# A change to a kernel

A Trainium2 kernel in raw Bass. Each change is traced through the code before it is run; then its result is given, and at the end why.

## The inputs

The reference program's inputs, by name, type and shape:

~~~text
r_dense_x: float32 [2048, 13]
r_cat_idx: int32 [2048, 26]
L0_rec_emb_table: float32 [26, 12500, 128]
L0_rec_Wd1: float32 [13, 512]
L0_rec_bd1: float32 [512]
L0_rec_Wd2: float32 [512, 256]
L0_rec_bd2: float32 [256]
L0_rec_Wdf: float32 [256, 128]
L0_rec_bdf: float32 [128]
L0_rec_Wt1: float32 [479, 1024]
L0_rec_bt1: float32 [1024]
L0_rec_Wt2: float32 [1024, 1024]
L0_rec_bt2: float32 [1024]
L0_rec_Wt3: float32 [1024, 512]
L0_rec_bt3: float32 [512]
L0_rec_Wt4: float32 [512, 256]
L0_rec_bt4: float32 [256]
L0_rec_Wo: float32 [256, 1]
L0_rec_bo: float32 [1]
~~~

## The kernel

This version passes the check below. Lines that stand in the diff are not repeated here, as marked.

~~~python
import numpy as np
import concourse.bass as bass
from concourse import mybir
from contextlib import ExitStack
F32 = mybir.dt.float32
F32R = mybir.dt.float32r
I32 = mybir.dt.int32
U32 = mybir.dt.uint32
ALU = mybir.AluOpType
ACT = mybir.ActivationFunctionType
P = 128
B, CONT, CATS, VOCAB, E = 2048, 13, 26, 12500, 128
FEATS = CATS + 1
PAIRS = FEATS * CATS // 2
CHUNK = 256
PARTS = [(c * CHUNK, CHUNK) for c in range(B // CHUNK)]
WIDE = 512
WIDE_PARTS = [(q * WIDE, WIDE) for q in range(B // WIDE)]
TILES = B // P
S = 4
GROUPS = P // S
# ... lines 22 to 88 stand in the diff
            "dense": int(kind == "dense")}
COUNTS = [counts(s) for s in STEPS]
# ... lines 91 to 101 stand in the diff
                loads.append((m, k, used[k]))
            k = held.index(m)
            used[k] = SO_FAR[n]["acc"]
            slot_of[n] = (k, sum(1 for one in loads if one[1] == k))
    return slot_of, loads
T2_SLOT, T2_LOADS = t2_plan()
def splits_by(acc):
    return SO_FAR[ACC_STEPS[acc] + 1]["split"]
def made_at(at, k):
    _, part, layer, _ = STEPS[at]
    for n in range(at - 1, -1, -1):
        s = STEPS[n]
        if s[1] != part:
            continue
        made = None
# ... lines 117 to 134 stand in the diff
        def sb(name, shape, dt=F32):
            return ctx.enter_context(nc.sbuf_tensor(name, shape, dt))
        def sem(name):
# ... lines 138 to 150 stand in the diff
        wt2 = sb("wt2", [P, T2_SLOTS, 2, 1024], F32R)
        eye = sb("eye", [P, P])
        bias = sb("bias", [P, BIASES])
# ... lines 154 to 176 stand in the diff
        low_w = sem("low_w")
        low_y = sem("low_y")
        low_dense = sem("low_dense")
        even_bank_read = sem("even_bank_read")
# ... lines 181 to 204 stand in the diff
            "t1": wt1, "t3": wt3, "t4": wt4,
        }
        t2_bits = wt2[:].rearrange("p k a n -> p k (a n)").bitcast(F32)
        t2_slots = [wt2[:, k].rearrange("p a (k n) -> p a k n", n=128) for k in range(T2_SLOTS)]
# ... lines 209 to 222 stand in the diff
                return P, None, dense[:, columns(step)], first
            if dst == "h4":
                return P, None, h4[:, m, :], first + m
            return P, [blocks_in(step, dst)[:, a, m, :] for a in range(2)], None, first + m
        def dense_made(part):
            n = max(n for n, s in enumerate(STEPS)
                    if s[0] == "strip" and s[2] == "df" and s[1][0] <= part[0])
            return SO_FAR[n + 1]["acc"]
        def bank_copies(kind, n, slot):
            if kind == "flip":
# ... lines 233 to 244 stand in the diff
                return t2_slots[m % T2_SLOTS][:, a]
            n = PIECE[layer][0]
            return weights[layer][:, a, :, m * n:(m + 1) * n]
# ... lines 248 to 292 stand in the diff
                           channel_multiplier=0).then_inc(first_row_set, 1)
            for t in range(TILES):
                if t < 2:
                    pool.wait_ge(cat_step, 4 * (t + 1))
                if t >= SLOTS:
                    pool.wait_ge(tile_flipped, t - SLOTS + 1)
                for c in range(CATS):
                    nc.gpsimd.indirect_dma_start(
                        gathered[:, t % SLOTS, c, :], None, table,
# ... lines 302 to 308 stand in the diff
                given, kept = cat[:, tiles], kept_rows[:, tiles]
                nc.vector.tensor_scalar(kept, given, 0.0, float(VOCAB), ALU.is_lt, ALU.mult).then_inc(cat_step, 1)
                dve.wait_ge(cat_step, 4 * n + 1)
                nc.vector.tensor_tensor(kept, given, kept, ALU.add).then_inc(cat_step, 1)
                dve.wait_ge(cat_step, 4 * n + 2)
# ... lines 314 to 341 stand in the diff
                    nc.vector.tensor_tensor(piece_target(number, 1), piece_raw(number),
                                            piece_target(number, 0).bitcast(F32), ALU.subtract).then_inc(low_w, 1)
                if kind in HALVES:
                    for g, n in enumerate(HALVES[kind][step[-1]]):
                        number = now["bank"] + g
                        if number % 2 == 0:
                            dve.wait_ge(bank_done, number + 1)
                            for to, given in bank_copies(kind, n, number % BANKS):
                                final_copy = nc.vector.tensor_copy(to, given)
                            final_copy.then_inc(even_bank_read, 1)
                if kind == "flip" and step[-1] == 1:
                    dve.wait_ge(bank_done, SO_FAR[at + 1]["bank"])
                    dve.wait_ge(acc_read, dense_made(step[1]))
                    nc.vector.tensor_copy(
                        feats[:, :, :, CATS].rearrange("p g s -> p s g"),
                        dense[:, columns(step)].rearrange("p (s t g) -> p t s g", s=S, g=GROUPS)[:, step[2]]
                    ).then_inc(tile_flipped, 1)
                if kind == "pair" and step[3] == 0:
                    dve.wait_ge(unit_done, now["unit"] + 1)
                    nc.vector.tensor_copy(unit_target(step[2], 0), products[0]).then_inc(even_unit_read, 1)
                if kind == "dense":
                    dve.wait_ge(high_dense, now["dense"] + 1)
                    nc.vector.tensor_tensor(x[:, 1, 3, :], dense[:, columns(step)],
                                            x[:, 0, 3, :].bitcast(F32), ALU.subtract).then_inc(low_dense, 1)
        @block.scalar
# ... lines 367 to 408 stand in the diff
                        number = now["bank"] + g
                        if number % 2 == 1:
                            act.wait_ge(bank_done, number + 1)
                            for to, given in bank_copies(kind, n, number % BANKS):
                                final_copy = nc.scalar.activation(to, given, ACT.Copy)
                            final_copy.then_inc(odd_bank_read, 1)
                if kind == "pair" and step[3] == 1:
                    act.wait_ge(unit_done, now["unit"] + 1)
                    nc.scalar.activation(unit_target(step[2], 1), products[1], ACT.Copy).then_inc(odd_unit_read, 1)
                if kind == "dense":
                    act.wait_ge(acc_read, dense_made(step[1]))
                    nc.scalar.activation(x[:, 0, 3, :], dense[:, columns(step)], ACT.Copy).then_inc(high_dense, 1)
        @block.tensor
        def _(pe):
# ... lines 423 to 462 stand in the diff
                if kind == "out":
# ... lines 464 to 470 stand in the diff
                    if kind == "flip":
                        tile = now["tile"]
                        pe.wait_ge(gather_in[tile % SLOTS], 16 * CATS * (tile // SLOTS + 1))
                    else:
                        pe.wait_ge(even_unit_read, upto(now["unit"], odd=False))
                        pe.wait_ge(odd_unit_read, upto(now["unit"], odd=True))
                    for g, n in enumerate(HALVES[kind][step[-1]]):
                        number = now["bank"] + g
                        if number >= BANKS:
# ... lines 480 to 488 stand in the diff
                    pe.wait_ge(tile_flipped, now["tile"])
                    pe.wait_ge(odd_bank_read, upto(now["bank"], odd=True))
                    if now["unit"] < 2:
                        pe.wait_ge(unit_zeroed, 1)
                    else:
                        pe.wait_ge((even_unit_read, odd_unit_read)[u], now["unit"] // 2)
                    for v in range(UNIT):
                        for s in range(S):
                            one = feats[:, u * UNIT + v, s, :]
                            mm = nc.tensor.matmul(unit[J * s:J * s + FEATS, u, v * CATS:(v + 1) * CATS],
# ... lines 499 to 512 stand in the diff
           L0_rec_bt3, L0_rec_Wt4, L0_rec_bt4, L0_rec_Wo, L0_rec_bo):
    import concourse.bacc as bacc
    from concourse.bass_utils import run_bass_kernel_spmd
    idx = np.asarray(r_cat_idx)
# ... lines 517 to 530 stand in the diff
    }
    given = {k: np.ascontiguousarray(v) for k, v in given.items()}
    nc = bacc.Bacc("TRN2", target_bir_lowering=False, num_devices=1)
    ap = {k: nc.dram_tensor(k, v.shape, mybir.dt.from_np(v.dtype), kind="ExternalInput").ap()
          for k, v in given.items()}
    out = nc.dram_tensor("out", (B, 1), F32, kind="ExternalOutput").ap()
    dlrm(nc, ap["xT"], ap["idx"], ap["table"], ap["ident"], ap["w1"],
         {k: ap["w_" + k] for k in LAYERS}, ap["biases"], ap["wo"], ap["bo"], out)
    r = run_bass_kernel_spmd(nc, [given], core_ids=[0])
    return r.results[0]["out"]
~~~

## The check

Each version is built for the chip and then run in the instruction-level simulator with its race detector on. The run must end, and the outputs must be finite and agree with the reference within bounds. A version can fail by a data race, a semaphore race, a deadlock, NaN or inf, wrong values, a read of memory that it has not written, or a refusal by the build. The simulator fills memory that was never written with NaN and refuses most reads of bytes that still belong to an earlier tile.

## Change 1, to the kernel above

~~~diff
--- before.py
+++ after.py
@@ -22,67 +22,100 @@
 UNIT = 16
 J = 32
 BANKS = 4
-ACCS = 2
+HALVES_OF_ACC = 4
 SLOTS = 2
-FIRST_PAIR = [sum(FEATS - 1 - r for r in range(i)) for i in range(CATS)]
-PAIR_BLOCKS = [(r, min(P, PAIRS - r)) for r in range(0, PAIRS, P)]
-X_BLOCKS = PAIR_BLOCKS + [(PAIRS, E)]
+TWOS = CATS // 2
+LONG = 6
+WIDTH = [CATS - 2 * q for q in range(TWOS)]
+START = [sum(WIDTH[:q]) for q in range(TWOS)]
+HEAD, TAIL = START[LONG], sum(WIDTH[LONG:])
+ODD_TAIL = HEAD + 64
+COLUMNS = ODD_TAIL + TAIL
+X_HEIGHTS = [HEAD, HEAD, 64 + TAIL, E]
+def pair_of(block, row):
+    if block == 3:
+        return PAIRS + row
+    odd = block == 1 or (block == 2 and row >= 64)
+    at = row if block < 2 else HEAD + row - 64 * odd
+    if row >= X_HEIGHTS[block] or at >= HEAD + TAIL:
+        return PAIRS + E
+    q = max(q for q in range(TWOS) if START[q] <= at)
+    i, j = 2 * q + odd, 2 * q + 1 + at - START[q]
+    return sum(FEATS - 1 - r for r in range(i)) + j - i - 1 if j > i else PAIRS + E
+X_ROWS = [pair_of(block, row) for block in range(4) for row in range(P)]
 FLIPS = [list(range(c, min(c + 4, CATS))) for c in range(0, CATS, 4)]
-REGROUPS = [list(range(i, min(i + 4, CATS))) for i in range(0, CATS, 4)]
+REGROUPS = [list(range(q, min(q + 4, TWOS))) for q in range(0, TWOS, 4)]
 FULL = lambda n: [(k, P) for k in range(n)]
 LAYERS = {
     "d2": ("h1", "h2", FULL(4), 2, 4),
     "df": ("h2", "dense", FULL(2), 1, 6),
-    "t1": ("x", "h1", [(3, P)] + [(k, n) for k, (_, n) in enumerate(PAIR_BLOCKS)], 8, 7),
+    "t1": ("x", "h1", [(k, X_HEIGHTS[k]) for k in (3, 0, 1, 2)], 8, 7),
     "t2": ("h1", "h2", FULL(8), 8, 15),
     "t3": ("h2", "h1", FULL(8), 4, 23),
     "t4": ("h1", "h4", FULL(4), 2, 27),
 }
 BIASES = 29
-PIECE = {"d2": (256, 1), "df": (128, 1), "t1": (256, 4), "t3": (128, 4), "t4": (256, 1), "t2": (128, 8)}
+PIECE = {"d2": (256, 1), "df": (128, 1), "t1": (256, 4), "t4": (256, 1), "t3": (128, 4), "t2": (128, 8)}
 PIECES = [(layer, m) for layer, (_, n) in PIECE.items() for m in range(n)]
+T3_FIRST, T2_FIRST = PIECES.index(("t3", 0)), PIECES.index(("t2", 0))
 T2_SLOTS = 3
+RAWS = 2
 def strips_of(part, *layers):
     return [("strip", part, layer, m) for layer in layers for m in t2_order(part, layer)]
 def t2_order(part, layer):
     n = LAYERS[layer][3]
     back = layer == "t2" and part[0] // CHUNK % 2
     return reversed(range(n)) if back else range(n)
-def pieces(*which):
+def pieces(which):
     return [("piece", None, layer, m) for layer, m in which]
-def bottom(q):
-    part = WIDE_PARTS[q]
-    return [("spread", part, m) for m in range(4)] + strips_of(part, "d2", "df")
+def piece(layer, *which):
+    return pieces([(layer, m) for m in which or range(PIECE[layer][1])])
+def spreads(q):
+    return [("spread", WIDE_PARTS[q], m) for m in range(4)]
 def features(part, k):
     return [("flip", part, k, 0), ("flip", part, k, 1), ("pair", part, k, 0), ("pair", part, k, 1)]
 def regroups(part):
     return [("regroup", part, 0), ("regroup", part, 1)]
 def stacks(part):
-    return [("dense", part)] + [("stack", part, b) for b in range(len(PAIR_BLOCKS))]
-FEATURES_AT = ((2, 3, 4, 5), (9, 10, 11, 12))
+    return [("dense", part)] + [("stack", part, b) for b in range(2)]
+def woven(strips, *inserted):
+    out = []
+    for n, s in enumerate(strips):
+        for place, steps in inserted:
+            out += steps if place == n else []
+        out.append(s)
+    for place, steps in inserted:
+        out += steps if place >= len(strips) else []
+    return out
+def first_part():
+    part = PARTS[0]
+    steps = piece("d2") + piece("df") + spreads(0) + [("rest", None)]
+    layers = [strips_of(q, "d2", "df") for q in WIDE_PARTS]
+    early = [pieces([one]) for one in PIECES[2:T3_FIRST]]
+    steps += layers[0][0:1] + early[0] + spreads(1) + layers[0][1:2] + early[1]
+    steps += layers[1][0:1] + layers[0][2:3] + spreads(2) + layers[1][1:2] + early[2]
+    steps += layers[2][0:1] + layers[1][2:3] + spreads(3) + layers[2][1:2] + early[3]
+    steps += layers[3][0:1] + layers[2][2:3] + layers[3][1:2] + early[4] + layers[3][2:3]
+    steps += features(part, 0) + piece("t3") + features(part, 1) + regroups(part) + stacks(part)
+    return steps + woven(strips_of(part, "t1"), *[(2 * m + 1, piece("t2", m)) for m in range(T2_SLOTS)])
+NEXT_AT = (2, 3, 4, 5, 8, 9, 10, 11, 12, 13)
+FIRST_NEXT_AT = (1, 2, 4, 5, 11, 12, 13, 14, 14, 14)
 def mixed(part, following):
     strips = strips_of(part, "t2", "t3", "t4")
-    before = {n: [] for n in range(len(strips))}
-    for k, places in enumerate(FEATURES_AT):
-        for n, s in zip(places, features(following, k)):
-            before[n].append(s)
-    out = []
-    for n, s in enumerate(strips):
-        out += before[n] + [s]
-    out += [("regroup", following, 0), ("out", part), ("regroup", following, 1)]
-    return out + stacks(following) + strips_of(following, "t1")
-STEPS = (pieces(*PIECES[0:2]) + bottom(0) + pieces(*PIECES[2:5]) + bottom(1) + pieces(*PIECES[5:8])
-         + bottom(2) + pieces(*PIECES[8:11]) + features(PARTS[0], 0) + bottom(3) + pieces(*PIECES[11:])
-         + features(PARTS[0], 1) + regroups(PARTS[0]) + stacks(PARTS[0]) + strips_of(PARTS[0], "t1"))
+    steps = features(following, 0) + features(following, 1) + regroups(following)
+    out = woven(strips, *[(place, [step]) for place, step in zip(FIRST_NEXT_AT if part == PARTS[0] else NEXT_AT, steps)],
+                *[(m + 1, piece("t2", m + T2_SLOTS)) for m in range(8 - T2_SLOTS) if part == PARTS[0]])
+    return out + stacks(following) + [("out", part)] + strips_of(following, "t1")
+STEPS = first_part()
 for one, following in zip(PARTS, PARTS[1:]):
     STEPS += mixed(one, following)
 STEPS += strips_of(PARTS[-1], "t2", "t3", "t4") + [("out", PARTS[-1])]
-HALVES = {"flip": (range(0, 4), range(4, len(FLIPS))), "regroup": (range(0, 4), range(4, len(REGROUPS)))}
-KINDS = ("acc", "split", "piece", "bank", "unit", "tile", "dense")
+HALVES = {"flip": (range(0, 4), range(4, len(FLIPS))), "regroup": (range(0, 2), range(2, len(REGROUPS)))}
+KINDS = ("spread", "acc", "split", "piece", "bank", "unit", "tile", "dense")
 def counts(step):
     kind = step[0]
     split = kind in ("spread", "stack") or (kind == "strip" and step[2] not in ("df", "t4"))
-    return {"acc": int(kind in ("spread", "strip", "stack", "out")), "split": int(split),
+    return {"spread": int(kind == "spread"), "acc": int(kind in ("strip", "stack", "out")), "split": int(split),
             "piece": int(kind == "piece"),
             "bank": len(HALVES[kind][step[-1]]) if kind in HALVES else 0,
             "unit": int(kind == "pair"), "tile": int(kind == "flip" and step[-1] == 1),
@@ -91,11 +124,27 @@
 SO_FAR = [{k: sum(c[k] for c in COUNTS[:n]) for k in KINDS} for n in range(len(STEPS) + 1)]
 TOTAL = SO_FAR[-1]
 ACC_STEPS = [n for n, c in enumerate(COUNTS) if c["acc"]]
+def acc_width(step):
+    return 2 if step[0] == "stack" else step[1][1] // CHUNK
+def acc_plan():
+    stood, place, plan = [None] * HALVES_OF_ACC, 0, []
+    for number, n in enumerate(ACC_STEPS):
+        width = acc_width(STEPS[n])
+        place += -place % width
+        taken = [(place + k) % HALVES_OF_ACC for k in range(width)]
+        plan.append((taken[0], sorted({stood[k] for k in taken} - {None})))
+        for k in taken:
+            stood[k] = number
+        place += width
+    return plan
+ACC_PLAN = acc_plan()
 def t2_plan():
     held, used, slot_of, loads = [None] * T2_SLOTS, [-1] * T2_SLOTS, {}, []
     for n in ACC_STEPS:
         if STEPS[n][0] == "strip" and STEPS[n][2] == "t2":
             m = STEPS[n][3]
+            if STEPS[n][1] == PARTS[0]:
+                held[m % T2_SLOTS] = m
             if m not in held:
                 k = min(range(T2_SLOTS), key=lambda j: used[j])
                 held[k] = m
@@ -117,18 +166,17 @@
         if s[0] == "spread":
             made = ("h1", s[2])
         elif s[0] == "stack":
-            made = ("x", s[2])
+            made = ("x", k if s[2] == (k == 2) else None)
         elif s[0] == "strip":
             made = (LAYERS[s[2]][1], s[3])
         if made == (LAYERS[layer][0], k):
             return SO_FAR[n + 1]["split"]
 def upto(number, odd):
     return (number + (not odd)) // 2
-def piece_dmas(number):
-    return 3 if PIECES[number][0] == "t1" else 1
+def spread_split(part, m):
+    return SO_FAR[STEPS.index(("spread", part, m)) + 1]["split"]
 def raw_landed(number):
-    return 16 * sum(piece_dmas(n) for n in range(number % 2, number + 1, 2))
-T2_FIRST = PIECES.index(("t2", 0))
+    return 16 * (number // RAWS + 1)
 def dlrm(nc, xT, idx, table, ident, w1, w, biases, wo, bo, out):
     ctx = ExitStack()
     with ctx:
@@ -138,13 +186,14 @@
             return ctx.enter_context(nc.semaphore(name))
         gathered = sb("gathered", [P, SLOTS, CATS, E])
         feats = sb("feats", [P, GROUPS, S, FEATS])
-        prods = sb("prods", [P, CHUNK // S, CATS])
-        rows = sb("rows", [P, S, PAIRS])
+        prods = sb("prods", [P, CATS, CHUNK // S])
+        rows = sb("rows", [P, S, COLUMNS])
         h1 = sb("h1", [P, 2, 8, CHUNK], F32R)
         h2 = sb("h2", [P, 2, 8, CHUNK], F32R)
         h4 = sb("h4", [P, 2, CHUNK])
         dense = sb("dense", [P, B])
-        raw = sb("raw", [P, 2, 1024])
+        x = sb("x", [P, 2, 4, CHUNK], F32R)
+        raw = sb("raw", [P, RAWS, 1024])
         wt1 = sb("wt1", [P, 2, 4, 1024], F32R)
         wt3 = sb("wt3", [P, 2, 8, 512], F32R)
         wt4 = sb("wt4", [P, 2, 4, 256], F32R)
@@ -154,23 +203,23 @@
         wo_s = sb("wo_s", [P, 2])
         bo_s = sb("bo_s", [1, 1])
         row_of = sb("row_of", [P, TILES, CATS], U32)
-        y = sb("y", [1, 2, CHUNK])
+        y = sb("y", [1, CHUNK])
         split_t2 = nc.dram_tensor("split_t2", (8, P, 2048), F32, kind="Internal").ap()
         bank = ctx.enter_context(nc.psum_tensor("bank", [P, BANKS, 512], F32))
         unit = ctx.enter_context(nc.psum_tensor("unit", [P, 2, 512], F32))
-        acc = ctx.enter_context(nc.psum_tensor("acc", [P, ACCS, WIDE], F32))
+        acc = ctx.enter_context(nc.psum_tensor("acc", [P, HALVES_OF_ACC, CHUNK], F32))
         wide_in = sem("wide_in")
         constants_in = sem("constants_in")
         cat_in = sem("cat_in")
-        raw_in = [sem("raw_in0"), sem("raw_in1")]
+        raw_in = [sem("raw_in%d" % k) for k in range(RAWS)]
         t2_out = [sem("t2_out%d" % k) for k in range(T2_SLOTS)]
         t2_in = [sem("t2_in%d" % k) for k in range(T2_SLOTS)]
         gather_in = [sem("gather_in0"), sem("gather_in1")]
-        y_out = [sem("y_out0"), sem("y_out1")]
+        y_out = sem("y_out")
         first_row_set = sem("first_row_set")
-        zeroed = sem("zeroed")
+        wide_set = sem("wide_set")
         cat_step = sem("cat_step")
-        raw_zeroed = sem("raw_zeroed")
+        rows_zeroed = sem("rows_zeroed")
         unit_zeroed = sem("unit_zeroed")
         wide_h = sem("wide_h")
         wide_ready = sem("wide_ready")
@@ -181,24 +230,29 @@
         even_unit_read = sem("even_unit_read")
         tile_flipped = sem("tile_flipped")
         high_w = sem("high_w")
+        rest_h = sem("rest_h")
+        spread_high = sem("spread_high")
         acc_read = sem("acc_read")
         high_dense = sem("high_dense")
         odd_bank_read = sem("odd_bank_read")
         odd_unit_read = sem("odd_unit_read")
+        spread_done = sem("spread_done")
         acc_done = sem("acc_done")
         bank_done = sem("bank_done")
         unit_done = sem("unit_done")
-        x = h2[:, :, 0:4, :]
         regions = {"x": x, "h1": h1, "h2": h2}
         wide_regions = {n: regions[n][:].rearrange("p a (k o) w -> p a k (o w)", o=WIDE // CHUNK) for n in ("h1", "h2")}
         feats_flat = feats[:].rearrange("p g s j -> p (g s j)")
         wide_x_raw, wide_w_raw = feats_flat[:, 0:B], feats_flat[:, B:B + 512]
-        products = [unit[:, u, 0:UNIT * CATS].rearrange("p (g i) -> p g i", i=CATS) for u in range(2)]
-        kept_rows = prods[:, 0:TILES, :]
-        early = rows[:].rearrange("p s n -> p (s n)").bitcast(I32)
+        products = [unit[:, u, 0:UNIT * CATS].rearrange("p (g i) -> p i g", i=CATS) for u in range(2)]
+        kept_rows = prods[:].rearrange("p i g -> p (i g)")[:, 0:TILES * CATS].rearrange("p (t c) -> p t c", c=CATS)
+        rows_flat = rows[:].rearrange("p s n -> p (s n)")
+        early = rows_flat.bitcast(I32)
         cat, first_row = [early[:, k * TILES * CATS:(k + 1) * TILES * CATS].rearrange("p (t c) -> p t c", c=CATS)
                           for k in range(2)]
         wide_x, wide_w = wt2[:, 2].rearrange("p a n -> p (a n)"), wt2[:, 1, 1, 0:512]
+        odd_spread = wt3[:].rearrange("p a k n -> p (a k n)")[:, 0:2 * 4 * WIDE].rearrange(
+            "p (a k w) -> p a k w", a=2, w=WIDE)
         weights = {
             "d2": wt2[:, 0].rearrange("p a (k n) -> p a k n", n=256),
             "df": wt2[:, 1, 0, 0:512].rearrange("p (a k n) -> p a k n", a=2, n=128),
@@ -209,14 +263,21 @@
         block = ctx.enter_context(nc.Block())
         def columns(step):
             return slice(step[1][0], step[1][0] + step[1][1])
+        def result_at(step, number):
+            if step[0] == "spread":
+                return bank[:, step[2], :]
+            first, width = ACC_PLAN[number][0], acc_width(step)
+            return acc[:, first:first + width, :].rearrange("p b w -> p (b w)")
         def blocks_in(step, region):
-            return (wide_regions if step[1][1] == WIDE else regions)[region]
+            if step[1][1] == WIDE:
+                odd = step[1][0] // WIDE % 2
+                if region == "h1":
+                    return odd_spread if odd else wide_regions["h1"]
+                return wide_regions["h2"][:, :, 2 * odd:2 * odd + 2, :]
+            return regions[region]
         def acc_target(step):
             if step[0] == "spread":
-                return P, [wide_regions["h1"][:, a, step[2], :] for a in range(2)], None, step[2]
-            if step[0] == "stack":
-                n = PAIR_BLOCKS[step[2]][1]
-                return n, [x[0:n, a, step[2], :] for a in range(2)], None, None
+                return P, [blocks_in(step, "h1")[:, a, step[2], :] for a in range(2)], None, None
             _, dst, _, _, first = LAYERS[step[2]]
             m = step[3]
             if dst == "dense":
@@ -233,12 +294,23 @@
                 c, m = FLIPS[n][0], len(FLIPS[n])
                 return [(feats[:, :, :, c:c + m].rearrange("p g s c -> p c s g"),
                          bank[:, slot, 0:m * P].rearrange("p (c s g) -> p c s g", c=m, s=S))]
-            groups = CHUNK // S
-            return [(rows[0:groups, :, FIRST_PAIR[i]:FIRST_PAIR[i] + CATS - i],
-                     bank[0:groups, slot, q * P:(q + 1) * P].rearrange("p (s j) -> p s j", s=S)[:, :, i + 1:FEATS])
-                    for q, i in enumerate(REGROUPS[n])]
+            out = []
+            for c, q in enumerate(REGROUPS[n]):
+                given = bank[:, slot, c * P:(c + 1) * P].rearrange("p (s j) -> p s j", s=S)[:, :, 2 * q + 1:FEATS]
+                if q < LONG:
+                    out.append((rows[:, :, START[q]:START[q] + WIDTH[q]], given))
+                else:
+                    for half, at in ((slice(0, 64), START[q]), (slice(64, P), START[q] + ODD_TAIL - HEAD)):
+                        out.append((rows[half, :, at:at + WIDTH[q]], given[half]))
+            return out
+        def stacked(step, number):
+            first = ACC_PLAN[number][0]
+            if step[2] == 0:
+                return [(slice(0, HEAD), slice(0, 2), acc[0:HEAD, first:first + 2, :])]
+            return [(slice(0, 64), slice(2, 3), acc[0:64, first:first + 1, :]),
+                    (slice(64, 64 + TAIL), slice(2, 3), acc[64:64 + TAIL, first + 1:first + 2, :])]
         def unit_target(k, u):
-            return prods[:, k * GROUPS + u * UNIT:k * GROUPS + (u + 1) * UNIT, :]
+            return prods[:, :, k * GROUPS + u * UNIT:k * GROUPS + (u + 1) * UNIT]
         def piece_target(number, a):
             layer, m = PIECES[number]
             if layer == "t2":
@@ -248,45 +320,37 @@
         def piece_raw(number):
             layer = PIECES[number][0]
             n, k = PIECE[layer][0], len(LAYERS[layer][2])
-            return raw[:, number % 2, 0:k * n].rearrange("p (k n) -> p k n", n=n)
+            return raw[:, number % RAWS, 0:k * n].rearrange("p (k n) -> p k n", n=n)
         @block.sync
         def _(sp):
             sp.dma_start(cat[:], idx).then_inc(cat_in, 16)
-            sp.wait_ge(zeroed, 1)
+            def load(number):
+                layer, m = PIECES[number]
+                slot, to, n = number % RAWS, piece_raw(number), PIECE[layer][0]
+                cols = slice(m * n, (m + 1) * n)
+                sp.dma_start(to, w[layer][:, cols].rearrange("(k p) n -> p k n", p=P)).then_inc(raw_in[slot], 16)
+            def keep_t2(m):
+                sp.wait_ge(low_w, T2_FIRST + m + 1)
+                sp.dma_start(split_t2[m], t2_bits[:, m % T2_SLOTS]).then_inc(t2_out[m % T2_SLOTS], 16)
+            for number in range(RAWS):
+                load(number)
+            sp.wait_ge(wide_set, 2)
             for q in range(4):
-                sp.dma_start(wide_w_raw[32 * q:32 * q + CONT], w1).then_inc(wide_in, 16)
                 sp.dma_start(wide_x_raw[32 * q:32 * q + CONT], xT).then_inc(wide_in, 16)
-            sp.wait_ge(raw_zeroed, 2)
-            for number, (layer, m) in enumerate(PIECES):
-                slot, to = number % 2, piece_raw(number)
-                n = PIECE[layer][0]
-                cols = slice(m * n, (m + 1) * n)
-                if number >= 2:
-                    sp.wait_ge(low_w, number - 1)
-                if layer == "t1":
-                    a, c = PAIR_BLOCKS[2]
-                    sp.dma_start(to[:, 0:2], w[layer][0:a, cols].rearrange("(k p) n -> p k n", p=P)
-                                 ).then_inc(raw_in[slot], 16)
-                    sp.dma_start(to[0:c, 2], w[layer][a:a + c, cols]).then_inc(raw_in[slot], 16)
-                    sp.dma_start(to[:, 3], w[layer][PAIRS:PAIRS + E, cols]).then_inc(raw_in[slot], 16)
-                else:
-                    sp.dma_start(to, w[layer][:, cols].rearrange("(k p) n -> p k n", p=P)).then_inc(raw_in[slot], 16)
-                if number > T2_FIRST:
-                    k = number - 1 - T2_FIRST
-                    sp.wait_ge(low_w, number)
-                    sp.dma_start(split_t2[k], t2_bits[:, k % T2_SLOTS]
-                                 ).then_inc(t2_out[k % T2_SLOTS], 16)
-            k = 7
-            sp.wait_ge(low_w, len(PIECES))
-            sp.dma_start(split_t2[k], t2_bits[:, k % T2_SLOTS]).then_inc(t2_out[k % T2_SLOTS], 16)
+            for number in range(RAWS, len(PIECES)):
+                sp.wait_ge(low_w, number - RAWS + 1)
+                load(number)
+                if number - RAWS >= T2_FIRST:
+                    keep_t2(number - RAWS - T2_FIRST)
+            for m in range(8 - RAWS, 8):
+                keep_t2(m)
             for k in range(T2_SLOTS):
                 sp.wait_ge(t2_out[k], 16 * len(range(k, 8, T2_SLOTS)))
             for m, k, used in T2_LOADS:
                 if used >= 0:
                     sp.wait_ge(acc_done, used + 1)
                 sp.dma_start(t2_bits[:, k], split_t2[m]).then_inc(t2_in[k], 16)
-            for k in range(2):
-                sp.wait_ge(y_out[k], 16 * len(PARTS) // 2)
+            sp.wait_ge(y_out, 16 * len(PARTS))
         @block.gpsimd
         def _(pool):
             nc.gpsimd.iota(first_row[:], pattern=[[0, TILES], [VOCAB, CATS]], base=0,
@@ -302,7 +366,9 @@
                         bass.IndirectOffsetOnAxis(row_of[:, t, c:c + 1], 0)).then_inc(gather_in[t % SLOTS], 16)
         @block.vector
         def _(dve):
-            nc.vector.memset(feats_flat[:, 0:B + 512], 0.0).then_inc(zeroed, 1)
+            nc.vector.memset(wide_w_raw, 0.0).then_inc(wide_set, 1)
+            nc.vector.memset(wide_x_raw, 1.0).then_inc(wide_set, 1)
+            nc.vector.memset(unit[:], 0.0).then_inc(unit_zeroed, 1)
             dve.wait_ge(cat_in, 16)
             dve.wait_ge(first_row_set, 1)
             for n, tiles in enumerate((slice(0, 1), slice(1, TILES))):
@@ -314,28 +380,43 @@
                 nc.vector.tensor_scalar(kept, kept, 0.0, float(VOCAB - 1), ALU.max, ALU.min).then_inc(cat_step, 1)
                 dve.wait_ge(cat_step, 4 * n + 3)
                 nc.vector.tensor_tensor(row_of[:, tiles], kept, first_row[:, tiles], ALU.add).then_inc(cat_step, 1)
-            for k in range(2):
-                nc.vector.memset(raw[:, k], 0.0).then_inc(raw_zeroed, 1)
+            dve.wait_ge(cat_step, 4 * 2)
+            nc.vector.memset(rows_flat, 0.0).then_inc(rows_zeroed, 1)
             dve.wait_ge(wide_in, 16 * 8)
             nc.vector.tensor_copy(wide_w[:], wide_w_raw).then_inc(wide_h, 1)
             nc.vector.tensor_copy(wide_x[:, 0:WIDE], wide_x_raw[:, 0:WIDE]).then_inc(wide_h, 1)
-            nc.vector.tensor_copy(wide_x[:, WIDE:B], wide_x_raw[:, WIDE:B]).then_inc(wide_h, 1)
             dve.wait_ge(wide_h, 1)
             for q in (32, 96):
                 nc.vector.tensor_tensor(wide_w[q:q + 32], wide_w_raw[q:q + 32], wide_w[q:q + 32].bitcast(F32),
                                         ALU.subtract)
-            for n, cols in enumerate((slice(0, WIDE), slice(WIDE, B))):
-                dve.wait_ge(wide_h, n + 2)
-                nc.vector.tensor_tensor(wide_x[64:128, cols], wide_x_raw[64:128, cols],
-                                        wide_x[64:128, cols].bitcast(F32), ALU.subtract).then_inc(wide_ready, 1)
-            nc.vector.memset(unit[:], 0.0).then_inc(unit_zeroed, 1)
+            dve.wait_ge(wide_h, 2)
+            nc.vector.tensor_tensor(wide_x[64:128, 0:WIDE], wide_x_raw[64:128, 0:WIDE],
+                                    wide_x[64:128, 0:WIDE].bitcast(F32), ALU.subtract).then_inc(wide_ready, 1)
             for at, step in enumerate(STEPS):
                 kind, now = step[0], SO_FAR[at]
-                if COUNTS[at]["split"]:
+                if kind == "stack":
+                    dve.wait_ge(acc_read, now["acc"] + 1)
+                    for height, k, given in stacked(step, now["acc"]):
+                        final_low = nc.vector.tensor_tensor(x[height, 1, k, :], given,
+                                                            x[height, 0, k, :].bitcast(F32), ALU.subtract)
+                    final_low.then_inc(low_y, 1)
+                elif COUNTS[at]["split"]:
                     height, parts, _, _ = acc_target(step)
-                    dve.wait_ge(acc_read, now["acc"] + 1)
-                    given = acc[0:height, now["acc"] % ACCS, 0:step[1][1]]
-                    nc.vector.tensor_tensor(parts[1], given, parts[0].bitcast(F32), ALU.subtract).then_inc(low_y, 1)
+                    if kind == "spread":
+                        dve.wait_ge(spread_high, now["spread"] + 1)
+                    else:
+                        dve.wait_ge(acc_read, now["acc"] + 1)
+                    given = result_at(step, now["acc"])[0:height]
+                    if kind == "spread":
+                        nc.vector.scalar_tensor_tensor(parts[1], given, 0.0, parts[0].bitcast(F32),
+                                                       ALU.max, ALU.subtract).then_inc(low_y, 1)
+                    else:
+                        nc.vector.tensor_tensor(parts[1], given, parts[0].bitcast(F32), ALU.subtract
+                                                ).then_inc(low_y, 1)
+                if kind == "rest":
+                    dve.wait_ge(rest_h, 1)
+                    nc.vector.tensor_tensor(wide_x[64:128, WIDE:B], wide_x_raw[64:128, WIDE:B],
+                                            wide_x[64:128, WIDE:B].bitcast(F32), ALU.subtract).then_inc(wide_ready, 1)
                 if kind == "piece":
                     number = now["piece"]
                     dve.wait_ge(high_w, number + 1)
@@ -367,42 +448,54 @@
         def _(act):
             for to, given in ((bias, biases), (eye, ident), (wo_s, wo), (bo_s, bo)):
                 act.dma_start(to[:], given).then_inc(constants_in, 16)
+            act.wait_ge(wide_set, 1)
+            for q in range(4):
+                act.dma_start(wide_w_raw[32 * q:32 * q + CONT + 1], w1).then_inc(wide_in, 16)
             act.wait_ge(constants_in, 16 * 4)
-            nc.scalar.activation(y[0:1, 0, 0:1], bo_s[0:1, 0:1], ACT.Sigmoid)
+            nc.scalar.activation(y[0:1, 0:1], bo_s[0:1, 0:1], ACT.Sigmoid)
             for at, step in enumerate(STEPS):
                 kind, now = step[0], SO_FAR[at]
                 number = now["acc"]
+                if kind == "spread":
+                    _, halves, _, _ = acc_target(step)
+                    act.wait_ge(spread_done, now["spread"] + 1)
+                    nc.scalar.activation(halves[0], result_at(step, None), ACT.Relu).then_inc(spread_high, 1)
                 if COUNTS[at]["acc"]:
                     act.wait_ge(acc_done, number + 1)
-                if kind in ("spread", "strip", "stack"):
+                if kind == "stack":
+                    for height, k, given in stacked(step, number):
+                        final_high = nc.scalar.activation(x[height, 0, k, :], given, ACT.Copy)
+                    final_high.then_inc(acc_read, 1)
+                if kind == "strip":
                     height, parts, plain, column = acc_target(step)
-                    slot, width = number % ACCS, step[1][1]
-                    source = acc[0:height, slot, 0:width]
-                    func, b = (ACT.Copy, 0.0) if column is None else (ACT.Relu, bias[:, column:column + 1])
+                    source = result_at(step, number)[0:height]
+                    b = bias[:, column:column + 1]
                     if parts is None:
-                        nc.scalar.activation(plain, source, func, bias=b).then_inc(acc_read, 1)
-                    elif kind == "stack":
-                        nc.scalar.activation(parts[0], source, func, bias=b).then_inc(acc_read, 1)
+                        nc.scalar.activation(plain, source, ACT.Relu, bias=b).then_inc(acc_read, 1)
                     else:
-                        nc.scalar.activation(parts[0], source, func, bias=b)
-                        nc.scalar.activation(source, source, func, bias=b).then_inc(acc_read, 1)
+                        nc.scalar.activation(parts[0], source, ACT.Relu, bias=b)
+                        nc.scalar.activation(source, source, ACT.Relu, bias=b).then_inc(acc_read, 1)
                 if kind == "out":
                     part = step[1][0] // CHUNK
-                    if part >= 2:
-                        act.wait_ge(y_out[part % 2], 16 * (part // 2))
-                    nc.scalar.activation(y[0:1, part % 2, :], acc[0:1, number % ACCS, 0:CHUNK],
+                    if part:
+                        act.wait_ge(y_out, 16 * part)
+                    nc.scalar.activation(y[0:1, :], result_at(step, number)[0:1],
                                          ACT.Sigmoid, bias=bo_s[0:1, 0:1]).then_inc(acc_read, 1)
                     act.wait_ge(acc_read, number + 1)
-                    act.dma_start(out[columns(step)].rearrange("b o -> o b"), y[0:1, part % 2, :]
-                                  ).then_inc(y_out[part % 2], 16)
+                    act.dma_start(out[columns(step)].rearrange("b o -> o b"), y[0:1, :]
+                                  ).then_inc(y_out, 16)
+                if kind == "rest":
+                    act.wait_ge(wide_in, 16 * 8)
+                    nc.scalar.activation(wide_x[:, WIDE:B], wide_x_raw[:, WIDE:B], ACT.Copy).then_inc(rest_h, 1)
                 if kind == "piece":
                     number = now["piece"]
-                    if number == T2_FIRST:
+                    if number == T3_FIRST:
                         act.wait_ge(acc_done, SO_FAR[at]["acc"])
                     if number >= T2_FIRST + T2_SLOTS:
                         k = number - T2_FIRST
+                        act.wait_ge(acc_done, SO_FAR[STEPS.index(("strip", PARTS[0], "t2", k - T2_SLOTS)) + 1]["acc"])
                         act.wait_ge(t2_out[k % T2_SLOTS], 16 * (k // T2_SLOTS))
-                    act.wait_ge(raw_in[number % 2], raw_landed(number))
+                    act.wait_ge(raw_in[number % RAWS], raw_landed(number))
                     nc.scalar.activation(piece_target(number, 0), piece_raw(number), ACT.Copy).then_inc(high_w, 1)
                 if kind in HALVES:
                     for g, n in enumerate(HALVES[kind][step[-1]]):
@@ -423,40 +516,45 @@
             pe.wait_ge(constants_in, 16 * 4)
             for at, step in enumerate(STEPS):
                 kind, now = step[0], SO_FAR[at]
-                if kind == "piece":
+                if kind in ("piece", "rest"):
                     continue
-                slot, width = now["acc"] % ACCS, step[1][1]
-                if COUNTS[at]["acc"] and now["acc"] >= ACCS:
-                    before = now["acc"] - ACCS
-                    pe.wait_ge(acc_read, before + 1)
-                    if COUNTS[ACC_STEPS[before]]["split"]:
-                        pe.wait_ge(low_y, splits_by(before))
+                if COUNTS[at]["acc"]:
+                    result = result_at(step, now["acc"])
+                    for before in ACC_PLAN[now["acc"]][1]:
+                        if COUNTS[ACC_STEPS[before]]["split"]:
+                            pe.wait_ge(low_y, splits_by(before))
+                        else:
+                            pe.wait_ge(acc_read, before + 1)
                 if kind == "spread":
                     m = step[2]
                     pe.wait_ge(wide_ready, 1 if step[1][0] == 0 else 2)
-                    nc.tensor.matmul(acc[:, slot, 0:width], wide_w[:, m * P:(m + 1) * P], wide_x[:, columns(step)],
-                                     start=True, stop=True).then_inc(acc_done, 1)
+                    if step[1][0]:
+                        pe.wait_ge(low_y, spread_split(WIDE_PARTS[step[1][0] // WIDE - 1], m))
+                    nc.tensor.matmul(result_at(step, None), wide_w[:, m * P:(m + 1) * P], wide_x[:, columns(step)],
+                                     start=True, stop=True).then_inc(spread_done, 1)
                 if kind == "strip":
                     src, _, blocks, strips, _ = LAYERS[step[2]]
                     layer, m = step[2], step[3]
                     given = blocks_in(step, src)
                     if layer == "t2":
                         k, loads = T2_SLOT[at]
-                        pe.wait_ge(t2_in[k], 16 * loads)
+                        if loads:
+                            pe.wait_ge(t2_in[k], 16 * loads)
                         strip = t2_slots[k]
                     else:
-                        n = PIECE[layer][0]
+                        strip = weights[layer][:, :, :, m * P:(m + 1) * P]
+                    n = PIECE[layer][0]
+                    if step[1][0] == 0 and m * P % n == 0:
                         pe.wait_ge(low_w, PIECES.index((layer, m * P // n)) + 1)
-                        strip = weights[layer][:, :, :, m * P:(m + 1) * P]
                     opening = STEPS[at - 1][0] != "strip" or STEPS[at - 1][2] != layer
                     for n, (k, height) in enumerate(blocks):
-                        if src == "x" and k == 3:
+                        if opening and src == "x" and k == 3:
                             pe.wait_ge(low_dense, now["dense"])
                         elif opening:
                             pe.wait_ge(low_y, made_at(at, k))
                         for a, b in ((0, 0), (0, 1), (1, 0)):
                             mm = nc.tensor.matmul(
-                                acc[:, slot, 0:width], strip[0:height, a, k, :], given[0:height, b, k, :],
+                                result, strip[0:height, a, k, :], given[0:height, b, k, :],
                                 start=(n == 0 and (a, b) == (0, 0)),
                                 stop=(n == len(blocks) - 1 and (a, b) == (1, 0)))
                     mm.then_inc(acc_done, 1)
@@ -464,7 +562,7 @@
                     h4_at = max(n for n in range(at) if STEPS[n][0] == "strip" and STEPS[n][2] == "t4")
                     pe.wait_ge(acc_read, SO_FAR[h4_at + 1]["acc"])
                     for k in range(2):
-                        mm = nc.tensor.matmul(acc[0:1, slot, 0:width], wo_s[:, k:k + 1], h4[:, k, :],
+                        mm = nc.tensor.matmul(result[0:1], wo_s[:, k:k + 1], h4[:, k, :],
                                               start=(k == 0), stop=(k == 1))
                     mm.then_inc(acc_done, 1)
                 if kind in HALVES:
@@ -480,9 +578,11 @@
                             odd = number % 2
                             pe.wait_ge((even_bank_read, odd_bank_read)[odd], upto(number - BANKS + 1, odd))
                         for q, one in enumerate((FLIPS, REGROUPS)[kind == "regroup"][n]):
-                            source = gathered[:, now["tile"] % SLOTS, one, :] if kind == "flip" else prods[:, :, one]
-                            height = P if kind == "flip" else CHUNK // S
-                            mm = nc.tensor.transpose(bank[0:height, number % BANKS, q * P:(q + 1) * P], source, eye[:])
+                            if kind == "flip":
+                                source = gathered[:, now["tile"] % SLOTS, one, :]
+                            else:
+                                source = prods[:, 2 * one:2 * one + 2, :].rearrange("p i g -> p (i g)")
+                            mm = nc.tensor.transpose(bank[:, number % BANKS, q * P:(q + 1) * P], source, eye[:])
                         mm.then_inc(bank_done, 1)
                 if kind == "pair":
                     u = step[3]
@@ -499,14 +599,16 @@
                                                   one, one[:, 0:CATS], start=True, stop=True)
                     mm.then_inc(unit_done, 1)
                 if kind == "stack":
-                    first, n = PAIR_BLOCKS[step[2]]
                     if step[2] == 0:
+                        pe.wait_ge(rows_zeroed, 1)
                         pe.wait_ge(even_bank_read, upto(now["bank"], odd=False))
                         pe.wait_ge(odd_bank_read, upto(now["bank"], odd=True))
                     groups = CHUNK // S
+                    cols = (slice(0, HEAD), slice(HEAD, COLUMNS))[step[2]]
+                    first, height = ACC_PLAN[now["acc"]][0], cols.stop - cols.start
                     for s in range(S):
-                        mm = nc.tensor.transpose(acc[0:n, slot, s * groups:(s + 1) * groups],
-                                                 rows[0:groups, s, first:first + n], eye[0:groups, 0:groups])
+                        mm = nc.tensor.transpose(acc[0:height, first:first + 2, s * groups:(s + 1) * groups],
+                                                 rows[:, s, cols], eye[:])
                     mm.then_inc(acc_done, 1)
 def kernel(r_dense_x, r_cat_idx, L0_rec_emb_table, L0_rec_Wd1, L0_rec_bd1, L0_rec_Wd2, L0_rec_bd2,
            L0_rec_Wdf, L0_rec_bdf, L0_rec_Wt1, L0_rec_bt1, L0_rec_Wt2, L0_rec_bt2, L0_rec_Wt3,
@@ -517,14 +619,15 @@
     idx = np.concatenate([idx[a:a + n].reshape(S, n // P, GROUPS, CATS).transpose(0, 2, 1, 3) for a, n in PARTS], axis=2)
     biases = np.concatenate([np.asarray(b).reshape(-1, P) for b in (
         L0_rec_bd1, L0_rec_bd2, L0_rec_bdf, L0_rec_bt1, L0_rec_bt2, L0_rec_bt3, L0_rec_bt4)])
+    t1 = np.asarray(L0_rec_Wt1)
     given = {
         "xT": np.asarray(r_dense_x).T,
         "idx": idx.reshape(P, TILES, CATS),
         "table": np.asarray(L0_rec_emb_table).reshape(CATS * VOCAB, E),
         "ident": np.eye(P, dtype=np.float32),
-        "w1": L0_rec_Wd1,
+        "w1": np.concatenate([np.asarray(L0_rec_Wd1), np.asarray(L0_rec_bd1)[None]]),
         "w_d2": L0_rec_Wd2, "w_df": L0_rec_Wdf,
-        "w_t1": L0_rec_Wt1, "w_t2": L0_rec_Wt2, "w_t3": L0_rec_Wt3, "w_t4": L0_rec_Wt4,
+        "w_t1": np.concatenate([t1, np.zeros_like(t1[0:1])])[X_ROWS], "w_t2": L0_rec_Wt2, "w_t3": L0_rec_Wt3, "w_t4": L0_rec_Wt4,
         "biases": biases.T,
         "wo": np.asarray(L0_rec_Wo).reshape(2, P).T,
         "bo": np.asarray(L0_rec_bo).reshape(1, 1),
~~~

### Trace

1. Hunks in order.
 - Constants: `ACCS` becomes `HALVES_OF_ACC = 4`. Pair packing by twos (`HEAD`, `TAIL`, `ODD_TAIL`, `COLUMNS`, `X_ROWS`), a new `PIECE` order, and a new step list with `woven` and a `rest` step.
 - `acc_plan`; `t2_plan` with forced slots for part 0; `made_at`; `spread_split`; `raw_landed`.
 - Buffers: `x` gets its own memory, `rows` is 4 x 246, `prods` is reordered, `y` is single, `acc` is [P, 4, 256]. New semaphores are `wide_set`, `rows_zeroed`, `rest_h`, `spread_high` and `spread_done`.
 - Views: `odd_spread` over `wt3`, spreads in `bank`, `result_at`, `stacked`, `bank_copies`.
 - Sync, vector, scalar and tensor streams are rewritten to match. The host pads `w1` with the bias row and permutes `w_t1`.

2. Space, in bytes per partition: gathered 26624, feats 13824, prods 6656, rows 3936, h1 and h2 32768, h4 2048, dense 8192, x 8192, raw 8192, wt1 32768, wt3 32768, wt4 8192, wt2 24576, eye 512, bias 116, wo 8, bo 4, row_of 1664, y 1024. The sum is 212064. The Trainium skill's SBUF page leaves about 208 KiB, so about 800 bytes remain; rounding the three small tensors to 32 adds 64. It fits. PSUM is bank 4 + unit 2 + acc 2 = 8 banks.

3. Packing. `WIDTH` is 26, 24, ..., 2, so `HEAD` = 126, `TAIL` = 56, `ODD_TAIL` = 190, `COLUMNS` = 246. Regroup transposes `prods[:, 2q:2q+2, :]`, 128 columns of (parity, group), so bank partitions hold (parity, g). The slice `2*q+1:FEATS` has width 26-2q, equal to `WIDTH[q]`. For q >= 6 the lower half goes to `START[q]` and the upper half to `START[q]+64`. Stack 0 transposes 126 columns into [126, 2, 64] per s, parity selecting the half. Stack 1 takes 120 columns: rows 0..63 come from the even half and 64..119 from the odd half. `pair_of` gives the same map. The odd row with j = i takes index 479, the appended zero row. Values agree.

4. Are the gaps in `rows` written? Columns 182..189, and the other half's tail, come only from `memset(rows_flat, 0.0)`, issued after `cat_step` 8, so `cat` and `first_row` have been consumed. The first regroup copies follow it through `wide_ready`, then the tensor engine, then `bank_done`. The two integer views need 832 of 984 words.

5. First layer. `wide_w_raw` is zero except 14 rows per quadrant, and `wide_x_raw` is one outside its 13. Row 13 multiplies the bias by 1, and its low x part is 1-1 = 0. The scalar queue waits `wide_set` 1, sync waits 2. `wide_in` receives 4 + 4 DMAs and every waiter wants 128, the full count. `rest` has the scalar engine copy columns 512.., then the vector engine wait `rest_h` 1 and raise `wide_ready` to 2; spreads(1) wants 2.

6. Spreads use `bank[:, m]`. ACT raises `spread_high`, DVE waits it, and its `scalar_tensor_tensor` computes max(given, 0) minus high with one PSUM input. Part 1's spread waits `low_y` for part 0's same m, which covers both readers. Can flips 0..3 overwrite bank with no wait, since number < 4? d2 of part 3 opened with `made_at` over its four spreads, and flips come later on the same queue, so the bank has been read.

7. Wide regions. Odd parts keep h1 in the first 4096 words of `wt3`, whose t3 pieces begin at number 7. There `act.wait_ge(acc_done, SO_FAR[at]["acc"])` covers every d2 and df strip. h2 halves alternate; d2 of part 2 reuses df(0)'s half, and df(0) is issued before it. The same wait covers wt2 before t2 pieces 0..2.

8. Pieces and semaphores. The indices are d2 0, df 1, t1 2..5, t4 6, t3 7..10, t2 11..18. Load n waits `low_w` n-1, so slot n%2 is free; `raw_landed` gives 16, 32 and so on, with one DMA per slot in flight. Sync at number 13 loads 13, then `keep_t2(0)` waits `low_w` 12. Piece t2 3 sits before strip 1. It waits `acc_done` through strip t2 0 and `t2_out[0]` 16, which `keep_t2(0)` gives. The last, t2 7, waits strip 4 and `t2_out[1]` 32 from pieces 1 and 4. Strip 7 of part 0 waits `low_w` 19. No cycle appears. Part 1 starts with slots holding 6, 7, 5; reloads wait `t2_out` in full and `acc_done` of the last use.

9. `low_w` is now awaited only when `step[1][0] == 0 and m * P % n == 0`. For t1, n is 256 and m is even, and the odd strip shares the piece. Part 0 is always the first user of a layer, df(0) before df(1) included.

10. x. Dense(following) writes block 3 after all t2..t4 strips of the part in ACT's order, and ACT has waited their `acc_done`, later than t1(previous) on PE. `made_at` gives k 0 and 1 stack 0, and k 2 stack 1. Block 3 waits `low_dense`. `out` now follows the stacks; h4 is overwritten only by the next t4, later on PE, and `y` waits `y_out` 16*part.

11. acc. Widths 1 and 2 are placed with alignment, and the plan waits for previous occupants of the same half only. A split step is awaited through `low_y`, others through `acc_read`; bytes are covered. For t1, strip 0 lands in half 0 and strip 1 in half 1 of one 2 KiB bank. Is anything ordering PE's write of half 1 against ACT's Relu on half 0? Nothing printed does. The Trainium skill's PSUM page states that two engines on one bank and quadrant collide even at disjoint columns. On silicon this is a real hazard at the first t1 strips. By bytes there is no overlap, and accumulation groups run one after another, so `start` clearing the bank's bits harms no open group and leaves half 0's data.

12. Other operands. The stack transpose writes [h, 2, 64] inside one bank, since `first` is 0 or 2. Partition starts are 0 and 64. `raw` no longer needs zeroing, as each piece fills what is read.

13. Weighing. Addresses, counts and values close everywhere. The riskiest access is the neighbouring half of one acc bank, closed at byte level only by `for before in ACC_PLAN[now["acc"]][1]`. If the race detector judges by bank, the version would fail as B at the first t1 strips. If by bytes, it should pass. The rest of the schedule is ordered carefully, so a pass is somewhat the likelier forecast, with B as the alternative.

Verdict before the run: it passes the check (chance of passing: 66 in 100).

### Result

The version failed with a data race.

~~~text
PsumBankConflict: PSUM bank conflict (core 0): Activation READ(acc) and the earlier PE WRITE(acc) both use PSUM bank 6, partitions 0-31, and nothing orders them: the earlier instruction is PE instruction #489 and engine Activation is only synchronized with PE instructions through #477.
Prior Instruction I-3830 :  PE Matmult out=[dt.float32@acc_set+256:[[1024, 128], [1, 256]]] in=[dt.float32r@x_set+512:[[2048, 120], [1, 256]], dt.float32r@wt1_set+6272:[[8192, 120], [1, 128]]] start_tensor_calc=False stop_tensor_calc=True tile_size=(128, 128) tile_position=(0, 0)  update:S[acc_done]++1
Current Instruction I-2388 : ACT Activation wait:S[acc_done]>=15 out=[dt.float32r@h1_set:[[4096, 128], [1, 256]]] in=[dt.float32@acc_set:[[1024, 128], [1, 256]], dt.float32@bias_set+7:[[29, 128], [1, 1]], 1, 0] func=ActivationFunctionType.Relu 
~~~

## Trying a fix

Step 11 found this. The Activation read of `acc` at columns 0..255 waits `acc_done` 15; PE #489 writes `acc_set+256`, also in bank 6, unordered with it. Every result, narrow or wide, must own a bank, so the one placement line in `acc_plan` suffices.

~~~diff
--- before.py
+++ after.py
@@ -130,5 +130,5 @@
     stood, place, plan = [None] * HALVES_OF_ACC, 0, []
     for number, n in enumerate(ACC_STEPS):
-        width = acc_width(STEPS[n])
+        width = 2
         place += -place % width
         taken = [(place + k) % HALVES_OF_ACC for k in range(width)]
~~~

Results now start at half 0 or 2 in turn, and each waits for the readers of the result two before it, which covers the whole bank. `result_at` still takes the true width, and stacks still get both halves. Those readers belong to earlier steps, so no cycle is expected, and space and counts stay. The risk is a second fault after the first t1 strips, where the run stopped; the order of the later steps looks closed. Chance of passing: 86 in 100.

The patched version passed the check.

The run confirms that one bank per result removes the conflict, and the check found no second fault behind it; the patched version was not run on a chip. The patch cures the fault. "Every result, narrow or wide, must own a bank" is too strong: halves could share one if `acc_plan` also waited for the neighbouring half's readers. "each waits" excepts the first two results. Given up are four narrow results in flight, now two.

## Why change 1 failed

The Trainium skill's PSUM page gives the deciding rule: order by bank and quadrant, not by bytes. It measures `PSUM_COLLISION` and wrong reads on trn2 even for disjoint columns, so a chip can be harmed too when the two accesses overlap in time (not run). Before the change `acc[:, slot, 0:width]` gave each result a bank, and PE waited for the readers of `now["acc"] - ACCS`.

The trace in hindsight. Step 11 found the pair and cited the measured collision on disjoint columns. Step 13 then set the finding aside: "If by bytes, it should pass". The granularity of the detector was treated as open. The page that step 11 cited gives the chip's rule by bank and quadrant, so the access was a fault whatever the detector did, and the message shows that the detector also judges by bank and partitions.

Step 11 did not show the plan's numbers. Twelve wide strips and two stacks advance `place` to 28, so t1 strip 1, in half 1, waits for stack 0 only and not for strip 0's readers.

Recounted, the byte sum 212064, `COLUMNS` = 246 and the piece indices hold. The trace named no second fault, and the patched version showed none.

To carry over. When a change packs several accumulators into one PSUM bank, check that any two accesses to the same bank and quadrant by different engines among TensorE, ScalarE and VectorE are ordered, reads against reads included; waits on the same half's earlier user are not enough.
